# A change to a kernel

A Trainium2 kernel in raw Bass. Each change is traced through the code before it is run; then its result is given, and at the end why.

## The inputs

From the reference program:

~~~python
kernel_name = 'mk_recurrent_d1_jaxref_r4_1e742a'
~~~

The reference program's inputs, by name, type and shape:

~~~text
L0_attn_hidden_states: float32 [8, 512, 256]
L0_attn_Wq: float32 [256, 256]
L0_attn_bq: float32 [256]
L0_attn_Wk: float32 [256, 256]
L0_attn_bk: float32 [256]
L0_attn_Wv: float32 [256, 256]
L0_attn_bv: float32 [256]
L0_attn_dist_emb: float32 [511, 16]
L0_attn_Wo: float32 [256, 256]
L0_attn_bo: float32 [256]
L0_attn_ln_gamma: float32 [256]
L0_attn_ln_beta: float32 [256]
L0_ffn_g1: float32 [256]
L0_ffn_be1: float32 [256]
L0_ffn_mix_w: float32 [256, 256]
L0_ffn_mix_b: float32 [256]
L0_ffn_g2: float32 [256]
L0_ffn_be2: float32 [256]
L0_ffn_router_w: float32 [256, 8]
L0_ffn_w1: float32 [8, 256, 1024]
L0_ffn_b1: float32 [8, 1024]
L0_ffn_w2: float32 [8, 1024, 256]
L0_ffn_b2: float32 [8, 256]
~~~

## The kernel

This version passes the check below. Parts that the changes do not touch are left out, as marked.

~~~python
from contextlib import ExitStack
import concourse.bass as bass
from concourse import mybir
F32 = mybir.dt.float32
BF16 = mybir.dt.bfloat16
I32 = mybir.dt.int32
ALU = mybir.AluOpType
ACT = mybir.ActivationFunctionType
AX = mybir.AxisListType
P = 128
B, S, E = 8, 512, 256
H, D = 16, 16
M_POS = 256
NE, F = 8, 1024
TOPK = 2
BH = B * H
ST = S // P
NT = B * ST
KC = E // P
FC = F // P
DA = D + 1
PARTS = 3
PAIRS = [(0, 0), (0, 1), (1, 0), (1, 1), (0, 2), (2, 0)]
KS = D * len(PAIRS)
WIN = 2 * S
# ... lines 26 to 38 stand in the diff
    def did(self, ins):
        ins.then_inc(self.sem, 1)
        self.n += 1
    def settle(self):
        wait(self.eng, self.sem, self.base + self.n)
    def settle_apart(self):
        self.settle()
        self.eng.memset(self.spare, 0.0)
def paired(eng, n, first, second):
    first(0, 0)
    with eng.Fori(0, (n - 2) // 2) as i:
# ... lines 50 to 58 left out
def inverse_sqrt(nc, step, var, eps, work):
    ve, a, y = (work[:, i] for i in range(3))
    step.did(nc.vector.tensor_scalar(ve, var, eps, None, ALU.add))
    step.settle()
    step.did(nc.vector.tensor_scalar(a.bitcast(I32), ve.bitcast(I32), 1, None, ALU.logical_shift_right))
    step.settle()
    step.did(nc.vector.tensor_scalar(y.bitcast(I32), a.bitcast(I32), -1, 0x5F3759DF, ALU.mult, ALU.add))
    step.settle()
    for _ in range(3):
        step.did(nc.vector.tensor_tensor(a, y, y, ALU.mult))
        step.settle()
        step.did(nc.vector.tensor_tensor(a, a, ve, ALU.mult))
        step.settle()
        step.did(nc.vector.tensor_scalar(a, a, -0.5, 1.5, ALU.mult, ALU.add))
        step.settle()
        step.did(nc.vector.tensor_tensor(y, y, a, ALU.mult))
        step.settle()
NORM_STEPS = 3 * ST + 15
def normalize(nc, step, src, dst, eps, stats):
# ... lines 78 to 83 left out
    step.settle()
    inverse_sqrt(nc, step, mv[:, :, 1], eps, work)
    for i in range(ST):
        step.did(nc.vector.tensor_scalar(dst[:, i], src[:, i], mv[:, i, 0:1], work[:, 2, i:i + 1], ALU.subtract, ALU.mult))
    step.settle()
def prep(nc, t, keep):
# ... lines 90 to 97 stand in the diff
        vec = sb("vecs", [P, len(VECS), E])
        V = {n: vec[:, i, :] for i, n in enumerate(VECS)}
        wq, wk, wv, mix = (sb(n, [P, KC, E]) for n in ("wq_sb", "wk_sb", "wv_sb", "mix_sb"))
        rw = sb("router_sb", [P, KC, NE])
        b2 = sb("b2_sb", [NE, E])
# ... lines 103 to 115 left out
        xnT = sb("xnT", [P, 2, KC, S])
        n1T = sb("n1T", [P, 2, KC, S])
        qk32 = sb("qk32", [P, 4, S])
        qkr = sb("qkr", [P, 4, S])
        part = [sb(f"part{i}", [P, 4, S], BF16) for i in range(PARTS)]
        va = sb("va", [P, ST, H, DA])
        zero = sb("zero", [P, 1])
        s_zero = sem("zero_set")
        n2 = sb("n2", [P, ST, E])
        n2T = sb("n2T", [P, KC, S])
        pr = sb("probs8", [P, ST, NE])
        rest = sb("rest8", [P, ST, NE])
        top = sb("top8", [P, ST, 8])
        m8 = sb("m8", [P, ST, 1])
        cb = sb("cb", [P, ST, NE])
        cT = sb("cT", [NE, S])
        s_const, s_xb_st, s_va_st, s_n2_st, s_part_st = (sem(n) for n in (
            "const_loaded", "xb_stored", "va_stored", "n2T_stored", "parts_stored"))
        s_x = [sem(f"x_loaded{i}") for i in range(2)]
        s_one, s_tab = sem("ones_set"), sem("tab_steps")
        s_d1, s_d2, s_d3 = sem("dve_first"), sem("dve_second"), sem("dve_router")
        s_xn, s_n1 = sem("xn_ready"), sem("n1_ready")
        s_pool = sem("pool_steps")
        s_tx, s_tn, s_qkp, s_vmp = sem("xn_turned"), sem("n1_turned"), sem("qk_product"), sem("vmix_product")
        s_cx, s_cn, s_qk = sem("xnT_copied"), sem("n1T_copied"), sem("qk_copied")
        s_vu, s_mu = sem("v_taken"), sem("mix_taken")
        s_n2, s_t2, s_c2, s_lg = sem("n2_ready"), sem("n2_turned"), sem("n2T_copied"), sem("logits_ready")
        s_sh, s_ex, s_cb = sem("logits_shifted"), sem("exp8_done"), sem("comb_ready")
        s_ct, s_cc, s_b2p, s_b2u = sem("comb_turned"), sem("combT_copied"), sem("b2_product"), sem("b2_added")
        NCONST = 12
        POOL_N = 6
        spare = sb("spare", [P, 1])
        block = ctx.enter_context(nc.Block())
        @block.sync
        def _(sp):
            sp.dma_start(ident[:], t["ident"]).then_inc(s_const, 16)
            for dst, src in ((wq, "Wq"), (wk, "Wk"), (wv, "Wv"), (mix, "mix_w"), (rw, "router_w")):
                sp.dma_start(dst[:], t[src].rearrange("(k p) n -> p k n", p=P)).then_inc(s_const, 16)
            sp.dma_start(vec[:], t["vecs"].partition_broadcast(P)).then_inc(s_const, 16)
            sp.dma_start(b2[:], t["b2"]).then_inc(s_const, 16)
            sp.dma_start(bqk[:], t["bqk"]).then_inc(s_const, 16)
            sp.dma_start(mask[:], t["mask"]).then_inc(s_const, 16)
            for i, name in enumerate(("tabq", "tabk")):
                sp.dma_start(tab32[:, i], t[name]).then_inc(s_const, 16)
            def load(g, par):
# ... lines 161 to 180 stand in the diff
                    load(g + 1, 1 - par)
# ... lines 182 to 206 stand in the diff
                step.did(nc.gpsimd.tensor_tensor(qkr[:], qk32[:], part[0][:], ALU.subtract))
                step.settle()
                step.did(nc.gpsimd.tensor_tensor(part[1][:], qkr[:], zeros, ALU.add))
                step.settle()
                step.did(nc.gpsimd.tensor_tensor(part[2][:], qkr[:], part[1][:], ALU.subtract))
# ... lines 212 to 242 stand in the diff
                tab.settle()
                tab.did(nc.vector.scalar_tensor_tensor(tmp32[:], tabh[:], mask[:, 0:1], tab32[:, i], ALU.mult, ALU.add))
                tab.settle()
                tab.did(nc.vector.tensor_copy(tabh[:], tmp32[:]))
                tab.settle()
                tab.did(nc.vector.scalar_tensor_tensor(dst[:], tabh[:], mask[:, 1:2], tmp32[:], ALU.mult, ALU.add))
            split_table(tabq, 0)
            tab.settle()
            split_table(tabk, 1)
            tab.settle()
            D1 = 2 * NORM_STEPS + 2
            def norm(step, src, dst, stats):
# ... lines 255 to 261 stand in the diff
                nc.vector.memset(spare[:], 0.0).then_inc(s_xn, 1)
                norm(step, xn[:, par], n1r, stats1)
                wait(dve, s_tn, (g - 1) * KC)
                step.did(nc.vector.tensor_tensor(n1r[:], n1r[:], over_tiles(V["g1"], ST), ALU.mult))
                step.settle()
                step.did(nc.vector.tensor_tensor(n1[:, par], n1r[:], over_tiles(V["be1"], ST), ALU.add))
# ... lines 268 to 277 stand in the diff
                    nc.vector.tensor_tensor(n1[:, par, i], n1[:, par, i], pv[:, E:2 * E], ALU.add).then_inc(s_mu, 1)
            D2 = 2 + NORM_STEPS + 2
# ... lines 280 to 287 stand in the diff
                step.settle()
                step.did(nc.vector.tensor_copy(x1, n2[:]))
                norm(step, n2, n1[:, par], stats2)
                step.did(nc.vector.tensor_tensor(n1[:, par], n1[:, par], over_tiles(V["g2"], ST), ALU.mult))
                step.settle()
                step.did(nc.vector.tensor_tensor(n2[:], n1[:, par], over_tiles(V["be2"], ST), ALU.add))
# ... lines 294 to 305 stand in the diff
                r.settle()
                r.did(nc.vector.tensor_tensor(pr[:], pr[:], m8[:].to_broadcast([P, ST, NE]), ALU.mult))
# ... lines 308 to 310 left out
                r.settle()
# ... lines 312 to 315 left out
                r.settle()
                r.did(nc.vector.tensor_tensor(cb[:], pr[:], rest[:], ALU.subtract))
                r.settle()
# ... lines 319 to 355 stand in the diff
                        nc.tensor.matmul(bank[6 + i % 2][:, 0:E], xnT[:, par, k, i * P:(i + 1) * P], wv[:, k],
                                         start=(k == 0), stop=(k == KC - 1))
                    for k in range(KC):
                        last = nc.tensor.matmul(bank[6 + i % 2][:, E:2 * E], n1T[:, par, k, i * P:(i + 1) * P],
# ... lines 360 to 382 stand in the diff
                last.then_inc(s_b2p, 1)
            paired(pe, B, first, second)
def experts(nc, t, keep):
# ... lines 386 to 393 stand in the diff
        rl = [ctx.enter_context(nc.psum_tensor(f"rl{i}", [P, 2, 512], F32)) for i in range(2)]
        w1 = [sb(f"w1_{i}", [P, KC, F]) for i in range(2)]
        w2 = [sb(f"w2_{i}", [P, FC, E]) for i in range(2)]
        b1 = sb("b1_sb", [P, NE, FC])
        tok = sb("tok", [P, B, KC, S])
        hid = sb("hid", [P, FC, S])
        stack = [sb(f"stack{i}", [KS, BH, LB], BF16) for i in range(2)]
        rel = sb("rel", [P, 4, 4, S])
        s_b1 = sem("b1_loaded")
        s_w = [sem(f"w_loaded{i}") for i in range(2)]
        s_st = [sem(f"stack_loaded{i}") for i in range(2)]
        s_tok = sem("tok_loaded")
        s_up, s_h, s_dn, s_y = sem("up_done"), sem("hid_ready"), sem("down_done"), sem("y_added")
        s_rm, s_ra, s_rv = sem("rel_done"), sem("rel_by_act"), sem("rel_by_dve")
        s_rs = [sem(f"rel_stored{i}") for i in range(4)]
        GH = B // 2
        block = ctx.enter_context(nc.Block())
        def steps(eng, body):
            with eng.Fori(0, NE // 2) as e2:
                for par in range(2):
                    for half in range(2):
                        with eng.Fori(0, GH) as gi:
                            body(e2 * 2 + par, e2, par, half, gi)
        def number(e, half, gi):
            return e * (2 * GH) + half * GH + gi
        @block.sync
        def _(sp):
            def body(e, e2, par, half, gi):
# ... lines 422 to 436 stand in the diff
        def _(act):
            def load_weights(e, par):
                wait(act, s_dn, (e - 1) * (2 * GH * ST))
                act.dma_start(w1[par][:], t["w1"][bass.ds(e, 1)].rearrange("o (k p) f -> p (o k) f", p=P)).then_inc(s_w[par], 16)
                act.dma_start(w2[par][:], t["w2"][bass.ds(e, 1)].rearrange("o (k p) d -> p (o k) d", p=P)).then_inc(s_w[par], 16)
            def load_stack(e, half):
                wait(act, s_rm, (e * 2 - 1 + half) * (GH * FC))
                for i, pair in enumerate(PAIRS):
                    src = (t["qparts"], t["kparts"])[half][pair[0]]
                    src = src.rearrange("b (h d) s -> d (b h) s", d=D)[:, :, bass.ds(e * LB, LB)]
                    act.dma_start(stack[half][i * D:(i + 1) * D], src).then_inc(s_st[half], 16)
            def turn(e, par, last=False):
                load_stack(e, 1)
                with act.Fori(0, GH) as gi:
                    body(e, None, par, 0, gi)
                if not last:
                    load_weights(e + 1, 1 - par)
                    load_stack(e + 1, 0)
                with act.Fori(0, GH) as gi:
                    body(e, None, par, 1, gi)
            def body(e, e2, par, half, gi):
# ... lines 458 to 472 stand in the diff
            turn(NE - 2, 0)
            turn(NE - 1, 1, last=True)
        @block.vector
        def _(dve):
            def body(e, e2, par, half, gi):
                n = number(e, half, gi)
# ... lines 479 to 505 stand in the diff
                    last.then_inc(s_up, 1)
                    who = (s_ra, s_rv)[f % 2]
                    wait(pe, who, n * 4 + f // 2)
                    for u in range(2):
                        i = gi * RU + (f * 2 + u)
                        lhs = stack[half][:, :, bass.ds(i, 1)].rearrange("p h o -> p (h o)")
                        rhs = tab[:, bass.ds(first - (f * 2 + u), S)]
                        last = nc.tensor.matmul(rl[f % 2][:, u], lhs, rhs, start=True, stop=True)
                    last.then_inc(s_rm, 1)
                for i in range(ST):
# ... lines 516 to 533 stand in the diff
        sc = [ctx.enter_context(nc.psum_tensor(f"sc{i}", [P, S], F32)) for i in range(2)]
        pt = [ctx.enter_context(nc.psum_tensor(f"pt{i}", [P, S], F32)) for i in range(2)]
        cx = [ctx.enter_context(nc.psum_tensor(f"cx{i}", [P, S], F32)) for i in range(2)]
        wo_ps = [ctx.enter_context(nc.psum_tensor(f"wo_ps{i}", [P, S], F32)) for i in range(2)]
        wo = sb("wo_sb", [P, NG, E])
# ... lines 539 to 551 left out
        cT = sb("ctxT", [P, NG, S])
# ... lines 553 to 557 left out
        s_const = sem("consts_loaded")
        s_rq = [sem(f"rq_loaded{i}") for i in range(2)]
        s_rk = [sem(f"rk_loaded{i}") for i in range(2)]
        s_qkv = [sem(f"qkv_loaded{i}") for i in range(2)]
        s_zero = sem("ctx_zeroed")
        s_sc, s_su = sem("scores_done"), sem("scores_taken")
        s_d = sem("dve_max_steps")
        s_nb, s_e = sem("neg_max_ready"), sem("exp_done")
        s_pt, s_pa, s_pd = sem("probs_turned"), sem("probsT_by_act"), sem("probsT_by_dve")
        s_pv, s_cs, s_bc, s_n = sem("ctx_done"), sem("ctx_copied"), sem("sums_spread"), sem("norm_steps")
        s_wo, s_h, s_f = sem("wo_done"), sem("out_norm_steps"), sem("final_steps")
        s_xl, s_g, s_out = sem("x_reloaded"), sem("gate_ready"), sem("out_stored")
        RQ0 = ST
        PV0 = 1
        NQKV = 2 * len(PAIRS) + 1
        spare = sb("att_spare", [P, ST + 1])
        pad = sb("pool_spare", [P, 2])
        s_pad = sem("pool_spare_set")
        block = ctx.enter_context(nc.Block())
        @block.sync
        def _(sp):
            sp.dma_start(wo[:], t["wo"]).then_inc(s_const, 16)
            sp.dma_start(sel[:], t["sel"]).then_inc(s_const, 16)
            sp.dma_start(gb[:], t["vecs"][VECS.index("ln_gamma"):VECS.index("ln_beta") + 1].partition_broadcast(P)).then_inc(s_const, 16)
# ... lines 582 to 588 stand in the diff
                            sp.dma_start(dst[i][n * D:(n + 1) * D], src[:, hg * HG:(hg + 1) * HG]).then_inc(s_qkv[i], 16)
                    src = t["va"][bass.ds(b * S, S)].rearrange("(t p) h d -> p t (h d)", p=P)
# ... lines 591 to 624 stand in the diff
                for h in range(H):
                    hg, j = h // HG, h % HG
                    if h < H - 1:
# ... lines 628 to 630 left out
                    rest(b, h, hg, j)
                after_batch(b)
            with eng.Fori(0, B - 1) as b:
                batch(b, False)
            batch(B - 1, True)
        @block.scalar
        def _(act):
# ... lines 638 to 650 stand in the diff
            def batch(b, last):
                for h in range(H):
                    rest(b, h, h // HG, h % HG)
                    if h < H - 1:
                        score(b, h + 1, (h + 1) // HG, (h + 1) % HG)
                    elif not last:
                        score(b + 1, 0, 0, 0)
                gate(b)
            score(0, 0, 0, 0)
            with act.Fori(0, B - 1) as b:
                batch(b, False)
            batch(B - 1, True)
        @block.vector
        def _(dve):
            for i in range(2):
                nc.vector.memset(cx[i][:], 0.0).then_inc(s_zero, 1)
# ... lines 667 to 705 stand in the diff
        def _(pe):
# ... lines 707 to 723 stand in the diff
                    nc.tensor.matmul(sc[i % 2][:], qs[g2][:, j, i * P:(i + 1) * P], ks[g2][:, j], start=False,
# ... lines 725 to 731 stand in the diff
                    for i in range(ST):
                        last = nc.tensor.transpose(pt[r % 2][:, i * P:(i + 1) * P], sm[:, j % 2, i, r * P:(r + 1) * P], ident[:])
# ... lines 734 to 756 stand in the diff
                                                wo[:, k], start=(k == 0), stop=(k == NG - 1), skip_group_check=True)
                    if i % 2:
                        last.then_inc(s_wo, 1)
            rounds(pe, score, rest, after_batch)
def program(nc, t):
    with ExitStack() as ctx:
        def sb(name, shape, dt=F32):
            return ctx.enter_context(nc.sbuf_tensor(name, shape, dt))
        keep = {
            "ident": sb("ident", [P, P]),
            "acc": sb("acc", [P, NT, E]),
            "comb": sb("comb", [P, NT, NE]),
# ... lines 769 to 822 left out
~~~

## The check

Each version is built for the chip and then run in the instruction-level simulator with its race detector on. The run must end, and the outputs must be finite and agree with the reference within bounds. A version can fail by a data race, a semaphore race, a deadlock, NaN or inf, wrong values, a read of memory that it has not written, or a refusal by the build. The simulator fills memory that was never written with NaN and refuses most reads of bytes that still belong to an earlier tile.

## Change 1, to the kernel above

~~~diff
--- before.py
+++ after.py
@@ -26,13 +26,17 @@
 LB = 64
 RU = 16
 PITCH = S * S + 1024
+ONE = 1
 EPS_LN, EPS_ATT = 1e-5, 1e-12
 SM_SCALE = float(D) ** -0.5
 VECS = ["bv", "bo", "mix_b", "g1", "be1", "g2", "be2", "ln_gamma", "ln_beta"]
+def start_at_one(eng, sems):
+    for s in sems:
+        eng.sem_inc(s, ONE)
 def wait(eng, sem, value):
     if isinstance(value, int) and value <= 0:
         return
-    eng.wait_ge(sem, value)
+    eng.wait_ge(sem, value + ONE)
 class Steps:
     def __init__(self, eng, sem, base, spare=None):
         self.eng, self.sem, self.base, self.n, self.spare = eng, sem, base, 0, spare
@@ -90,8 +94,10 @@
     with ExitStack() as ctx:
         def sb(name, shape, dt=F32):
             return ctx.enter_context(nc.sbuf_tensor(name, shape, dt))
+        sems = []
         def sem(name):
-            return ctx.enter_context(nc.semaphore(name))
+            sems.append(ctx.enter_context(nc.semaphore(name)))
+            return sems[-1]
         ident = keep["ident"]
         acc, comb, tabq, tabk = keep["acc"], keep["comb"], keep["tabq"], keep["tabk"]
         bank = [ctx.enter_context(nc.psum_tensor(f"prep_bank{i}", [P, 512], F32)) for i in range(8)]
@@ -161,20 +167,20 @@
                 wait(sp, s_xn, g - 1)
                 sp.dma_start(xs[:, par], t["x"][bass.ds(g * S, S)].rearrange("(t p) e -> p t e", p=P)).then_inc(s_x[par], 16)
             def store(g, par):
-                sp.wait_ge(s_pool, g * POOL_N + 1)
+                sp.wait_ge(s_pool, g * POOL_N + 1 + ONE)
                 sp.dma_start(t["xnbo"][bass.ds(g * S, S)].rearrange("(t p) e -> p t e", p=P), xb[:]).then_inc(s_xb_st, 16)
-                sp.wait_ge(s_pool, g * POOL_N + POOL_N)
+                sp.wait_ge(s_pool, g * POOL_N + POOL_N + ONE)
                 for i in range(PARTS):
                     for c in range(4):
                         dst = (t["qparts"], t["kparts"])[c // 2]
                         dst = dst[i, bass.ds(g, 1)].rearrange("o (c p) s -> (o c) p s", c=2)[c % 2]
                         sp.dma_start(dst, part[i][:, c]).then_inc(s_part_st, 16)
-                sp.wait_ge(s_vu, (g + 1) * ST)
+                sp.wait_ge(s_vu, (g + 1) * ST + ONE)
                 sp.dma_start(t["va"][bass.ds(g * S, S)].rearrange("(t p) h d -> p t (h d)", p=P),
                              va[:].rearrange("p t h d -> p t (h d)")).then_inc(s_va_st, 16)
             def second(g, par):
                 dst = t["flatT"][bass.ds(g * P, P)]
-                sp.wait_ge(s_c2, (g + 1) * KC)
+                sp.wait_ge(s_c2, (g + 1) * KC + ONE)
                 sp.dma_start(dst, n2T[:]).then_inc(s_n2_st, 16)
             def first(g, par):
                 if not (isinstance(g, int) and g == B - 1):
@@ -182,25 +188,26 @@
                 store(g, par)
             load(0, 0)
             paired(sp, B, first, second)
-            sp.wait_ge(s_xb_st, 16 * B)
-            sp.wait_ge(s_part_st, 16 * B * PARTS * 4)
-            sp.wait_ge(s_va_st, 16 * B)
-            sp.wait_ge(s_n2_st, 16 * B)
+            sp.wait_ge(s_xb_st, 16 * B + ONE)
+            sp.wait_ge(s_part_st, 16 * B * PARTS * 4 + ONE)
+            sp.wait_ge(s_va_st, 16 * B + ONE)
+            sp.wait_ge(s_n2_st, 16 * B + ONE)
         @block.gpsimd
         def _(pool):
+            start_at_one(pool, sems)
             nc.gpsimd.memset(va[:], 1.0).then_inc(s_one, 1)
             nc.gpsimd.memset(zero[:], 0.0).then_inc(s_zero, 1)
-            pool.wait_ge(s_zero, 1)
+            pool.wait_ge(s_zero, 1 + ONE)
             zeros = zero[:].unsqueeze(2).to_broadcast([P, 4, S])
-            pool.wait_ge(s_const, 16 * NCONST)
+            pool.wait_ge(s_const, 16 * NCONST + ONE)
             def first(g, par):
                 step = Steps(pool, s_pool, g * POOL_N)
-                pool.wait_ge(s_xn, g + 1)
+                pool.wait_ge(s_xn, g + 1 + ONE)
                 wait(pool, s_xb_st, 16 * g)
                 step.did(nc.gpsimd.tensor_tensor(xb[:], xn[:, par], over_tiles(V["bo"], ST), ALU.add))
                 wait(pool, s_n2, g - 1)
                 step.did(nc.gpsimd.tensor_tensor(xm[:, par], xn[:, par], over_tiles(V["mix_b"], ST), ALU.add))
-                pool.wait_ge(s_qk, 4 * (g + 1))
+                pool.wait_ge(s_qk, 4 * (g + 1) + ONE)
                 wait(pool, s_part_st, 16 * PARTS * 4 * g)
                 step.did(nc.gpsimd.tensor_tensor(part[0][:], qk32[:], zeros, ALU.add))
                 step.settle()
@@ -212,31 +219,31 @@
             paired(pool, B, first, lambda g, par: None)
         @block.scalar
         def _(act):
-            act.wait_ge(s_const, 16 * NCONST)
+            act.wait_ge(s_const, 16 * NCONST + ONE)
             def first(g, par):
                 for k in range(KC):
-                    act.wait_ge(s_tx, (g * KC) + k + 1)
+                    act.wait_ge(s_tx, (g * KC) + k + 1 + ONE)
                     nc.scalar.copy(xnT[:, par, k], bank[k][:]).then_inc(s_cx, 1)
                 for k in range(KC):
-                    act.wait_ge(s_tn, (g * KC) + k + 1)
+                    act.wait_ge(s_tn, (g * KC) + k + 1 + ONE)
                     nc.scalar.copy(n1T[:, par, k], bank[2 + k][:]).then_inc(s_cn, 1)
                 wait(act, s_pool, g * POOL_N)
                 for c in range(4):
-                    act.wait_ge(s_qkp, g * 4 + c + 1)
+                    act.wait_ge(s_qkp, g * 4 + c + 1 + ONE)
                     nc.scalar.activation(qk32[:, c], bank[4 + c % 2][:], ACT.Identity, bias=bqk[:, c:c + 1]).then_inc(s_qk, 1)
             def second(g, par):
                 wait(act, s_n2_st, 16 * g)
                 for k in range(KC):
-                    act.wait_ge(s_t2, g * KC + k + 1)
+                    act.wait_ge(s_t2, g * KC + k + 1 + ONE)
                     nc.scalar.copy(n2T[:, k], bank[k][:]).then_inc(s_c2, 1)
-                act.wait_ge(s_sh, g + 1)
+                act.wait_ge(s_sh, g + 1 + ONE)
                 nc.scalar.activation(pr[:], pr[:], ACT.Exp).then_inc(s_ex, 1)
-                act.wait_ge(s_ct, g + 1)
+                act.wait_ge(s_ct, g + 1 + ONE)
                 nc.scalar.copy(cT[:], bank[3][0:NE, :]).then_inc(s_cc, 1)
             paired(act, B, first, second)
         @block.vector
         def _(dve):
-            dve.wait_ge(s_const, 16 * NCONST)
+            dve.wait_ge(s_const, 16 * NCONST + ONE)
             tab = Steps(dve, s_tab, 0)
             def split_table(dst, i):
                 tab.did(nc.vector.tensor_copy(tabh[:], tab32[:, i]))
@@ -255,7 +262,7 @@
                 normalize(nc, step, src, dst, EPS_LN, stats)
             def first(g, par):
                 step = Steps(dve, s_d1, g * D1, spare[:])
-                dve.wait_ge(s_x[par], (g + 2 - par) * 8)
+                dve.wait_ge(s_x[par], (g + 2 - par) * 8 + ONE)
                 wait(dve, s_pool, (g - 1) * POOL_N)
                 wait(dve, s_tx, (g - 1) * KC)
                 norm(step, xs[:, par], xn[:, par], stats1)
@@ -268,10 +275,10 @@
                 step.settle()
                 nc.vector.memset(spare[:], 0.0).then_inc(s_n1, 1)
                 wait(dve, s_va_st, 16 * g)
-                dve.wait_ge(s_one, 1)
-                dve.wait_ge(s_pool, g * POOL_N + 2)
-                for i in range(ST):
-                    dve.wait_ge(s_vmp, g * ST + i + 1)
+                dve.wait_ge(s_one, 1 + ONE)
+                dve.wait_ge(s_pool, g * POOL_N + 2 + ONE)
+                for i in range(ST):
+                    dve.wait_ge(s_vmp, g * ST + i + 1 + ONE)
                     pv = bank[6 + i % 2]
                     nc.vector.tensor_tensor(va[:, i, :, 0:D], pv[:, 0:E].rearrange("p (h d) -> p h d", h=H),
                                             V["bv"].rearrange("p (h d) -> p h d", h=H), ALU.add).then_inc(s_vu, 1)
@@ -280,8 +287,8 @@
             D3 = 7 + 2 * ST
             def second(g, par):
                 step = Steps(dve, s_d2, g * D2, spare[:])
-                dve.wait_ge(s_mu, (g + 1) * ST)
-                dve.wait_ge(s_pool, g * POOL_N + 2)
+                dve.wait_ge(s_mu, (g + 1) * ST + ONE)
+                dve.wait_ge(s_pool, g * POOL_N + 2 + ONE)
                 x1 = acc[:, bass.ds(g * ST, ST)]
                 wait(dve, s_t2, g * KC)
                 step.did(nc.vector.tensor_tensor(n2[:], n1[:, par], xm[:, par], ALU.add))
@@ -294,12 +301,12 @@
                 step.settle()
                 nc.vector.memset(spare[:], 0.0).then_inc(s_n2, 1)
                 r = Steps(dve, s_d3, g * D3, spare[:])
-                dve.wait_ge(s_lg, g + 1)
+                dve.wait_ge(s_lg, g + 1 + ONE)
                 lg = bank[2][:, 0:ST * NE].rearrange("p (t e) -> p t e", t=ST)
                 r.did(nc.vector.tensor_reduce(m8[:], lg, AX.X, ALU.max))
                 r.settle()
                 nc.vector.tensor_tensor(pr[:], lg, m8[:].to_broadcast([P, ST, NE]), ALU.subtract).then_inc(s_sh, 1)
-                dve.wait_ge(s_ex, g + 1)
+                dve.wait_ge(s_ex, g + 1 + ONE)
                 r.did(nc.vector.tensor_reduce(m8[:], pr[:], AX.X, ALU.add))
                 r.settle()
                 r.did(nc.vector.reciprocal(m8[:], m8[:]))
@@ -319,37 +326,37 @@
                 r.did(nc.vector.tensor_copy(comb[:, bass.ds(g * ST, ST)], cb[:]))
                 r.settle()
                 nc.vector.memset(spare[:], 0.0).then_inc(s_cb, 1)
-                dve.wait_ge(s_b2p, g + 1)
+                dve.wait_ge(s_b2p, g + 1 + ONE)
                 for i in range(2):
                     a2 = acc[:, bass.ds(g * ST + i * 2, 2)]
                     nc.vector.tensor_tensor(a2, a2, bank[4 + i][:].rearrange("p (t e) -> p t e", t=2),
                                             ALU.add).then_inc(s_b2u, 1)
             paired(dve, B, first, second)
-            dve.wait_ge(s_b2u, 2 * B)
+            dve.wait_ge(s_b2u, 2 * B + ONE)
         @block.tensor
         def _(pe):
-            pe.wait_ge(s_const, 16 * NCONST)
+            pe.wait_ge(s_const, 16 * NCONST + ONE)
             def turn(dst, src, done):
                 for k in range(KC):
                     for i in range(ST):
                         last = nc.tensor.transpose(dst[k][:, i * P:(i + 1) * P], src[:, i, k * P:(k + 1) * P], ident[:])
                     last.then_inc(done, 1)
             def first(g, par):
-                pe.wait_ge(s_xn, g + 1)
+                pe.wait_ge(s_xn, g + 1 + ONE)
                 turn(bank[0:2], xn[:, par], s_tx)
-                pe.wait_ge(s_n1, g + 1)
+                pe.wait_ge(s_n1, g + 1 + ONE)
                 turn(bank[2:4], n1[:, par], s_tn)
-                pe.wait_ge(s_cx, KC * (g + 1))
+                pe.wait_ge(s_cx, KC * (g + 1) + ONE)
                 wait(pe, s_b2u, 2 * (g - 1))
                 for c in range(4):
                     if c >= 2:
-                        pe.wait_ge(s_qk, g * 4 + c - 1)
+                        pe.wait_ge(s_qk, g * 4 + c - 1 + ONE)
                     w = (wq, wk)[c // 2]
                     for k in range(KC):
                         last = nc.tensor.matmul(bank[4 + c % 2][:], w[:, k, (c % 2) * P:(c % 2 + 1) * P],
                                                 xnT[:, par, k], start=(k == 0), stop=(k == KC - 1))
                     last.then_inc(s_qkp, 1)
-                pe.wait_ge(s_cn, KC * (g + 1))
+                pe.wait_ge(s_cn, KC * (g + 1) + ONE)
                 for i in range(ST):
                     wait(pe, s_mu, g * ST + i - 1)
                     for k in range(KC):
@@ -360,23 +367,23 @@
                                                 mix[:, k], start=(k == 0), stop=(k == KC - 1))
                     last.then_inc(s_vmp, 1)
             def second(g, par):
-                pe.wait_ge(s_n2, g + 1)
+                pe.wait_ge(s_n2, g + 1 + ONE)
                 turn(bank[0:2], n2, s_t2)
-                pe.wait_ge(s_c2, KC * (g + 1))
+                pe.wait_ge(s_c2, KC * (g + 1) + ONE)
                 for i in range(ST):
                     for k in range(KC):
                         last = nc.tensor.matmul(bank[2][:, i * NE:(i + 1) * NE], n2T[:, k, i * P:(i + 1) * P],
                                                 rw[:, k], start=(k == 0), stop=(k == KC - 1))
                 last.then_inc(s_lg, 1)
-                pe.wait_ge(s_cb, g + 1)
+                pe.wait_ge(s_cb, g + 1 + ONE)
                 for i in range(ST):
                     last = nc.tensor.transpose(bank[3][0:NE, i * P:(i + 1) * P], cb[:, i], ident[:])
                 last.then_inc(s_ct, 1)
-                pe.wait_ge(s_cc, g + 1)
+                pe.wait_ge(s_cc, g + 1 + ONE)
                 if isinstance(g, int) and g == B - 1:
-                    pe.wait_ge(s_qk, 4 * B)
+                    pe.wait_ge(s_qk, 4 * B + ONE)
                 else:
-                    pe.wait_ge(s_qk, (g + 2) * 4)
+                    pe.wait_ge(s_qk, (g + 2) * 4 + ONE)
                 for i in range(ST):
                     last = nc.tensor.matmul(bank[4 + i // 2][:, (i % 2) * E:(i % 2 + 1) * E], cT[:, i * P:(i + 1) * P],
                                             b2[:], start=True, stop=True)
@@ -386,8 +393,10 @@
     with ExitStack() as ctx:
         def sb(name, shape, dt=F32):
             return ctx.enter_context(nc.sbuf_tensor(name, shape, dt))
+        sems = []
         def sem(name):
-            return ctx.enter_context(nc.semaphore(name))
+            sems.append(ctx.enter_context(nc.semaphore(name)))
+            return sems[-1]
         acc, comb, tabq, tabk = keep["acc"], keep["comb"], keep["tabq"], keep["tabk"]
         up = [ctx.enter_context(nc.psum_tensor(f"up{i}", [P, 512], F32)) for i in range(2)]
         dn = [ctx.enter_context(nc.psum_tensor(f"dn{i}", [P, 512], F32)) for i in range(2)]
@@ -422,15 +431,16 @@
                 n = number(e, half, gi)
                 dst = (t["relq"], t["relk"])[half]
                 for j in range(4):
-                    sp.wait_ge(s_ra, n * 4 + j + 1)
-                    sp.wait_ge(s_rv, n * 4 + j + 1)
+                    sp.wait_ge(s_ra, n * 4 + j + 1 + ONE)
+                    sp.wait_ge(s_rv, n * 4 + j + 1 + ONE)
                     at = (e * LB + gi * RU + j * 4) * S
                     sp.dma_start(dst[:, bass.ds(at, 4 * S)], rel[:, j].rearrange("p u s -> p (u s)")).then_inc(s_rs[j], 16)
             steps(sp, body)
             for j in range(4):
-                sp.wait_ge(s_rs[j], 16 * NE * 2 * GH)
+                sp.wait_ge(s_rs[j], 16 * NE * 2 * GH + ONE)
         @block.gpsimd
         def _(pool):
+            start_at_one(pool, sems)
             pool.dma_start(b1[:], t["b1"]).then_inc(s_b1, 16)
             pool.dma_start(tok[:], t["flatT"].rearrange("(b p) k s -> p b k s", p=P)).then_inc(s_tok, 16)
         @block.scalar
@@ -458,15 +468,15 @@
                 n = number(e, half, gi)
                 for j in range(4):
                     for f in (2 * j, 2 * j + 1):
-                        act.wait_ge(s_up, n * FC + f + 1)
+                        act.wait_ge(s_up, n * FC + f + 1 + ONE)
                         nc.scalar.activation(hid[:, f], up[f % 2][:], ACT.Silu,
                                              bias=b1[:, bass.ds(e, 1), f:f + 1].rearrange("p a b -> p (a b)")).then_inc(s_h, 1)
-                    act.wait_ge(s_rm, n * FC + 2 * j + 1)
-                    act.wait_ge(s_rs[j], n * 16)
+                    act.wait_ge(s_rm, n * FC + 2 * j + 1 + ONE)
+                    act.wait_ge(s_rs[j], n * 16 + ONE)
                     nc.scalar.copy(rel[:, j, 0:2], rl[0][:]).then_inc(s_ra, 1)
             load_weights(0, 0)
             load_stack(0, 0)
-            act.wait_ge(s_b1, 16)
+            act.wait_ge(s_b1, 16 + ONE)
             with act.Fori(0, NE // 2 - 1) as e2:
                 for par in range(2):
                     turn(e2 * 2 + par, par)
@@ -479,27 +489,27 @@
                 g = gi + half * GH
                 wait(dve, s_y, n * ST)
                 for j in range(4):
-                    dve.wait_ge(s_rm, n * 8 + 2 * j + 2)
+                    dve.wait_ge(s_rm, n * 8 + 2 * j + 2 + ONE)
                     wait(dve, s_rs[j], n * 16)
                     nc.vector.tensor_copy(rel[:, j, 2:4], rl[1][:]).then_inc(s_rv, 1)
                 for i in range(ST):
-                    dve.wait_ge(s_dn, n * ST + i + 1)
+                    dve.wait_ge(s_dn, n * ST + i + 1 + ONE)
                     a1 = acc[:, bass.ds(g * ST + i, 1)].rearrange("p o e -> p (o e)")
                     c1 = comb[:, bass.ds(g * ST + i, 1), bass.ds(e, 1)].rearrange("p a b -> p (a b)")
                     nc.vector.scalar_tensor_tensor(a1, dn[i % 2][:, 0:E], c1, a1, ALU.mult, ALU.add).then_inc(s_y, 1)
             steps(dve, body)
-            dve.wait_ge(s_y, NE * NT)
+            dve.wait_ge(s_y, NE * NT + ONE)
         @block.tensor
         def _(pe):
             def body(e, e2, par, half, gi):
                 n = number(e, half, gi)
                 tab = (tabq, tabk)[half]
                 first = pe.snap((S - 1) - e * LB - gi * RU)
-                pe.wait_ge(s_w[par], e2 * 32 + 32)
-                pe.wait_ge(s_st[half], (e + 1) * 16 * len(PAIRS))
+                pe.wait_ge(s_w[par], e2 * 32 + 32 + ONE)
+                pe.wait_ge(s_st[half], (e + 1) * 16 * len(PAIRS) + ONE)
                 for f in range(FC):
                     if f >= 2:
-                        pe.wait_ge(s_h, n * FC + f - 1)
+                        pe.wait_ge(s_h, n * FC + f - 1 + ONE)
                     for k in range(KC):
                         last = nc.tensor.matmul(up[f % 2][:], w1[par][:, k, f * P:(f + 1) * P],
                                                 tok[:, bass.ds(gi + half * GH, 1), k].rearrange("p o s -> p (o s)"), start=(k == 0), stop=(k == KC - 1))
@@ -516,18 +526,20 @@
                     wait(pe, s_y, n * ST + max(i - 1, 0))
                     for f in range(FC):
                         if i == 0:
-                            pe.wait_ge(s_h, n * FC + f + 1)
+                            pe.wait_ge(s_h, n * FC + f + 1 + ONE)
                         last = nc.tensor.matmul(dn[i % 2][:, 0:E], hid[:, f, i * P:(i + 1) * P], w2[par][:, f],
                                                 start=(f == 0), stop=(f == FC - 1))
                     last.then_inc(s_dn, 1)
-            pe.wait_ge(s_tok, 16)
+            pe.wait_ge(s_tok, 16 + ONE)
             steps(pe, body)
 def attention(nc, t, keep):
     with ExitStack() as ctx:
         def sb(name, shape, dt=F32):
             return ctx.enter_context(nc.sbuf_tensor(name, shape, dt))
+        sems = []
         def sem(name):
-            return ctx.enter_context(nc.semaphore(name))
+            sems.append(ctx.enter_context(nc.semaphore(name)))
+            return sems[-1]
         ident, acc = keep["ident"], keep["acc"]
         HG = 4
         NG = H // HG
@@ -582,7 +594,7 @@
             with sp.Fori(0, B) as b:
                 for hg in range(NG):
                     i = hg % 2
-                    sp.wait_ge(s_pv, b * NG + (hg - 1 + PV0))
+                    sp.wait_ge(s_pv, b * NG + (hg - 1 + PV0) + ONE)
                     for dst, name, side in ((qs, "qparts", 0), (ks, "kparts", 1)):
                         for n, pair in enumerate(PAIRS):
                             src = t[name][pair[side], bass.ds(b, 1)].rearrange("o (h d) s -> d (o h) s", d=D)
@@ -591,34 +603,35 @@
                     sp.dma_start(vs[i][:], src[:, :, hg * HG * DA:(hg + 1) * HG * DA]).then_inc(s_qkv[i], 16)
                     for j in range(HG):
                         n = b * H + (hg * HG + j)
-                        sp.wait_ge(s_sc, n * ST)
-                        sp.wait_ge(s_su, n * ST)
+                        sp.wait_ge(s_sc, n * ST + ONE)
+                        sp.wait_ge(s_su, n * ST + ONE)
                         for dst, name, done in ((rk, "relk", s_rk), (rq, "relq", s_rq)):
                             src = t[name][bass.ds(n, 1), 0:S * S].rearrange("o (t p s) -> p (o t) s", p=P, s=S)
                             sp.dma_start(dst[j % 2][:], src).then_inc(done[j % 2], 16)
         @block.gpsimd
         def _(pool):
+            start_at_one(pool, sems)
             nc.gpsimd.memset(pad[:, 0:1], 0.0).then_inc(s_pad, 1)
-            pool.wait_ge(s_pad, 1)
-            pool.wait_ge(s_const, 48)
+            pool.wait_ge(s_pad, 1 + ONE)
+            pool.wait_ge(s_const, 48 + ONE)
             with pool.Fori(0, B) as b:
-                pool.wait_ge(s_f, b * 5)
+                pool.wait_ge(s_f, b * 5 + ONE)
                 pool.dma_start(xo[:], t["xnbo"][bass.ds(b * S, S)].rearrange("(t p) e -> p t e", p=P)).then_inc(s_xl, 16)
                 pool.dma_start(xx[:], t["x"][bass.ds(b * S, S)].rearrange("(t p) e -> p t e", p=P)).then_inc(s_xl, 16)
                 step = Steps(pool, s_f, b * 5)
-                pool.wait_ge(s_h, (b + 1) * (2 + NORM_STEPS))
+                pool.wait_ge(s_h, (b + 1) * (2 + NORM_STEPS) + ONE)
                 step.did(nc.gpsimd.tensor_tensor(oo[:], oo[:], over_tiles(gb[:, 0], ST), ALU.mult))
                 step.settle()
                 step.did(nc.gpsimd.tensor_tensor(oo[:], oo[:], over_tiles(gb[:, 1], ST), ALU.add))
                 step.settle()
-                pool.wait_ge(s_g, b + 1)
+                pool.wait_ge(s_g, b + 1 + ONE)
                 step.did(nc.gpsimd.tensor_tensor(oo[:], oo[:], acc[:, bass.ds(b * ST, ST)], ALU.mult))
                 step.settle()
                 step.did(nc.gpsimd.tensor_tensor(oo[:], oo[:], xx[:], ALU.add))
                 step.settle()
                 step.did(nc.gpsimd.tensor_tensor(pad[:, 1:2], pad[:, 0:1], pad[:, 0:1], ALU.add))
                 pool.dma_start(t["out"][bass.ds(b * S, S)].rearrange("(t p) e -> p t e", p=P), oo[:]).then_inc(s_out, 16)
-            pool.wait_ge(s_out, 16 * B)
+            pool.wait_ge(s_out, 16 * B + ONE)
         def rounds(eng, score, rest, after_batch):
             score(0, 0, 0, 0)
             def batch(b, last):
@@ -638,13 +651,13 @@
             def score(b, h, hg, j):
                 head = b * H + h
                 for i in range(ST):
-                    act.wait_ge(s_nb, head + 1)
+                    act.wait_ge(s_nb, head + 1 + ONE)
                     nc.scalar.activation(sm[:, j % 2, i], sm[:, j % 2, i], ACT.Exp, bias=nb[:, j % 2, i:i + 1],
                                          scale=SM_SCALE).then_inc(s_e, 1)
             def rest(b, h, hg, j):
                 head = b * H + h
                 for i in range(0, ST, 2):
-                    act.wait_ge(s_pt, head * ST + i + 1)
+                    act.wait_ge(s_pt, head * ST + i + 1 + ONE)
                     nc.scalar.copy(pT[:, j, i], pt[0][:]).then_inc(s_pa, 1)
             def gate(b):
                 nc.scalar.activation(acc[:, bass.ds(b * ST, ST)], acc[:, bass.ds(b * ST, ST)], ACT.Silu).then_inc(s_g, 1)
@@ -667,39 +680,39 @@
             def score(b, h, hg, j):
                 head = b * H + h
                 step = Steps(dve, s_d, head * ST)
-                dve.wait_ge(s_rq[j % 2], (b * (H // 2) + (h // 2 + 1)) * 16)
+                dve.wait_ge(s_rq[j % 2], (b * (H // 2) + (h // 2 + 1)) * 16 + ONE)
                 wait(dve, s_pt, (head - 1) * ST)
                 for i in range(ST):
-                    dve.wait_ge(s_sc, head * ST + (i + 1 + RQ0))
+                    dve.wait_ge(s_sc, head * ST + (i + 1 + RQ0) + ONE)
                     nc.vector.memset(spare[:, i:i + 1], 0.0)
                     nc.vector.tensor_tensor_reduce(sm[:, j % 2, i], sc[i % 2][:], rq[j % 2][:, i], 1.0, -3.0e38,
                                                    ALU.add, ALU.max, mx[:, j % 2, i:i + 1]).then_inc(s_su, 1)
-                dve.wait_ge(s_su, head * ST + (ST + RQ0))
+                dve.wait_ge(s_su, head * ST + (ST + RQ0) + ONE)
                 nc.vector.tensor_scalar(nb[:, j % 2], mx[:, j % 2], -SM_SCALE, None, ALU.mult).then_inc(s_nb, 1)
             def rest(b, h, hg, j):
                 head = b * H + h
                 for i in range(1, ST, 2):
-                    dve.wait_ge(s_pt, head * ST + i + 1)
+                    dve.wait_ge(s_pt, head * ST + i + 1 + ONE)
                     nc.vector.tensor_copy(pT[:, j, i], pt[1][:]).then_inc(s_pd, 1)
                 if j == HG - 1:
                     group = b * NG + hg
                     step = Steps(dve, s_n, group * 2)
-                    dve.wait_ge(s_pv, group + (1 + PV0))
+                    dve.wait_ge(s_pv, group + (1 + PV0) + ONE)
                     nc.vector.tensor_copy(cs[:], cx[hg % 2][:]).then_inc(s_cs, 1)
-                    dve.wait_ge(s_bc, group + 1)
+                    dve.wait_ge(s_bc, group + 1 + ONE)
                     step.did(nc.vector.reciprocal(rc[:], wo_ps[0][:]))
                     step.settle()
-                    dve.wait_ge(s_wo, b * 2)
+                    dve.wait_ge(s_wo, b * 2 + ONE)
                     step.did(nc.vector.tensor_tensor(cT[:, hg], cs[:], rc[:], ALU.mult))
             def after_batch(b):
                 step = Steps(dve, s_h, b * (2 + NORM_STEPS), spare[:, ST:ST + 1])
-                dve.wait_ge(s_xl, (b + 1) * 32)
+                dve.wait_ge(s_xl, (b + 1) * 32 + ONE)
                 for i in range(2):
-                    dve.wait_ge(s_wo, b * 2 + i + 1)
+                    dve.wait_ge(s_wo, b * 2 + i + 1 + ONE)
                     step.did(nc.vector.tensor_tensor(hh[:, 2 * i:2 * i + 2], wo_ps[i][:].rearrange("p (t e) -> p t e", t=2),
                                                      xo[:, 2 * i:2 * i + 2], ALU.add))
                 step.settle()
-                dve.wait_ge(s_out, b * 16)
+                dve.wait_ge(s_out, b * 16 + ONE)
                 normalize(nc, step, hh, oo, EPS_ATT, stats)
             rounds(dve, score, rest, after_batch)
         @block.tensor
@@ -707,17 +720,17 @@
             pe.sem_inc(s_sc, RQ0)
             pe.sem_inc(s_su, RQ0)
             pe.sem_inc(s_pv, PV0)
-            pe.wait_ge(s_const, 48)
-            pe.wait_ge(s_zero, 2)
+            pe.wait_ge(s_const, 48 + ONE)
+            pe.wait_ge(s_zero, 2 + ONE)
             def score(b, h, hg, j):
                 head = b * H + h
                 g2 = hg % 2
-                pe.wait_ge(s_rk[j % 2], (b * (H // 2) + (h // 2 + 1)) * 16)
+                pe.wait_ge(s_rk[j % 2], (b * (H // 2) + (h // 2 + 1)) * 16 + ONE)
                 if j == 0:
-                    pe.wait_ge(s_qkv[g2], (b * 2 + (hg // 2 + 1)) * (16 * NQKV))
+                    pe.wait_ge(s_qkv[g2], (b * 2 + (hg // 2 + 1)) * (16 * NQKV) + ONE)
                 for i in range(ST):
                     if not (isinstance(head, int) and head == 0 and i < 2):
-                        pe.wait_ge(s_su, head * ST + (i - 1 + RQ0))
+                        pe.wait_ge(s_su, head * ST + (i - 1 + RQ0) + ONE)
                     for r in range(ST):
                         nc.tensor.matmul(sc[i % 2][:, r * P:(r + 1) * P], rk[j % 2][:, r, i * P:(i + 1) * P], ident[:],
                                          start=(r == 0), stop=False, is_transpose=True, skip_group_check=True)
@@ -725,7 +738,7 @@
                                      stop=True, skip_group_check=True).then_inc(s_sc, 1)
             def rest(b, h, hg, j):
                 head = b * H + h
-                pe.wait_ge(s_e, (head + 1) * ST)
+                pe.wait_ge(s_e, (head + 1) * ST + ONE)
                 for r in range(ST):
                     who, at = (s_pa, s_pd)[r % 2], head * (ST // 2) + r // 2
                     wait(pe, who, at)
@@ -734,23 +747,23 @@
                     last.then_inc(s_pt, 1)
                 if j == HG - 1:
                     group = b * NG + hg
-                    pe.wait_ge(s_pa, (head + 1) * (ST // 2))
-                    pe.wait_ge(s_pd, (head + 1) * (ST // 2))
+                    pe.wait_ge(s_pa, (head + 1) * (ST // 2) + ONE)
+                    pe.wait_ge(s_pd, (head + 1) * (ST // 2) + ONE)
                     if hg > 0:
-                        pe.wait_ge(s_n, (group - 1) * 2)
+                        pe.wait_ge(s_n, (group - 1) * 2 + ONE)
                     for r in range(ST):
                         for k in range(HG):
                             last = nc.tensor.matmul(cx[hg % 2][32 * k:32 * k + DA], vs[hg % 2][:, r, k * DA:(k + 1) * DA],
                                                     pT[:, k, r], start=(r == 0), stop=(r == ST - 1), skip_group_check=True)
                     last.then_inc(s_pv, 1)
-                    pe.wait_ge(s_cs, group + 1)
+                    pe.wait_ge(s_cs, group + 1 + ONE)
                     if hg == 0:
-                        pe.wait_ge(s_h, b * (2 + NORM_STEPS))
+                        pe.wait_ge(s_h, b * (2 + NORM_STEPS) + ONE)
                     else:
-                        pe.wait_ge(s_n, group * 2)
+                        pe.wait_ge(s_n, group * 2 + ONE)
                     nc.tensor.matmul(wo_ps[0][:], sel[:], cs[:], start=True, stop=True).then_inc(s_bc, 1)
             def after_batch(b):
-                pe.wait_ge(s_n, (b + 1) * (NG * 2))
+                pe.wait_ge(s_n, (b + 1) * (NG * 2) + ONE)
                 for i in range(ST):
                     for k in range(NG):
                         last = nc.tensor.matmul(wo_ps[i // 2][:, (i % 2) * E:(i % 2 + 1) * E], cT[:, k, i * P:(i + 1) * P],
~~~

### Trace

1. Hunks in diff order.
 - Constants: `ONE = 1`, new `start_at_one` (a `sem_inc` of 1 on every semaphore in a list), and `wait` now asks for `value + ONE`.
 - `prep`, `experts` and `attention`: `sem` also appends each handle to `sems`.
 - `prep` sync, gpsimd, scalar, vector and tensor: every `wait_ge` threshold gains `ONE`. The Pool queue begins with `start_at_one(pool, sems)`.
 - `experts`: the same on all its queues, with Pool again the raiser. Semaphores touched include `s_rs`, `s_ra`, `s_rv`, `s_up`, `s_rm`, `s_h`, `s_dn`, `s_y`.
 - `attention`: the same. PE keeps `sem_inc(s_sc, RQ0)`, `sem_inc(s_su, RQ0)` and `sem_inc(s_pv, PV0)`.
 No buffer, bank, shape or index changes.

2. Are all semaphores created before Pool uses the list? In `prep`, `zero_set`, `const_loaded` through `b2_added` are made above `nc.Block()`. In `experts` the printed ones end with `s_rs`, and in `attention` with `s_pad`. Each list is local to its function. `sems` is complete when the Pool body is traced, so each handle gets one increment.

3. Is any wait left unshifted? All printed direct `wait_ge` lines take `+ ONE`, and `Steps.settle` goes through `wait`. The early return tests the unshifted value: `wait(dve, s_tx, (g - 1) * KC)` at g=0 gives -2 and returns. At g=1 as a static number it gives 0 and returns. With a loop register, g=1 gives threshold 1, met once Pool has raised the semaphore. At g=2 it is 2+1=3. Unprinted regions are unchanged, so they hold no edited wait; direct waits inside them cannot be checked.

4. Can the new start deadlock? `start_at_one` is first on Pool, with no wait ahead of it. Pool then does the memset of `zero` and `pool.wait_ge(s_zero, 1 + ONE)`: 1 from the start plus 1 from the memset is 2. `s_const` ends at 12*16+1=193, the threshold. `s_part_st` ends at 16*8*12+1=1537, equal to the final wait. In `experts`, `s_rs[j]` ends at 16*8*2*4+1=1025, again equal. In `attention`, `s_zero` reaches 3 for `2 + ONE`. No cycle appears.

5. Can the extra unit let a wait pass too early in value? Once Pool's unit has arrived, both sides are one higher, so the old condition holds exactly. Before it arrives, a threshold v+1 needs v+1 real increments, which is stricter than before. In both states at least v real increments exist. Numerical damage or an unwritten read does not follow from this.

6. Which increments meet each wait? Full-total waits are unambiguous: `s_const >= 193` needs all twelve DMAs and Pool's unit. Intermediate waits differ. ACT in `prep` does `act.wait_ge(s_tx, (g * KC) + k + 1 + ONE)`: at g=0, k=0 the threshold is 2. The producers are PE in `turn(bank[0:2], xn[:, par], s_tx)`, which posts `last.then_inc(done, 1)` for k=0 and again for k=1 with no wait between, and Pool's `eng.sem_inc(s, ONE)`.
 - Pool first: value 1, then PE's k=0 makes 2, and the wait opens on Pool's unit and PE's first.
 - Pool late: PE's k=0 and k=1 make 2, and the wait opens with Pool's unit absent.
 Two different sets of increments meet the same wait.

7. Does an earlier wait order Pool's `s_tx` unit before PE's? PE first passes `pe.wait_ge(s_const, 16 * NCONST + ONE)`, which requires Pool's unit on `s_const`. It then passes `pe.wait_ge(s_xn, g + 1 + ONE)`, threshold 2 at g=0, which needs DVE's one and Pool's one. In creation order `s_const` precedes `s_xn`, and `s_xn` precedes `s_pool` and then `s_tx`. Pool walks the list in that order, so its `s_tx` unit comes after both units that PE is known to have seen. DVE's `Steps` waits on `s_tab` and `s_d1` concern handles created before `s_xn` too. No printed line orders Pool's raise of `s_tx` before PE's transposes. The Trainium skill's overview says engines have their own streams, run in parallel, and synchronise only through semaphores. Timing makes Pool early in practice, but nothing guarantees it.

8. Is the ambiguity isolated? `s_qkp` shows it again: PE posts c=0 and c=1 without a wait on `s_qk` (`if c >= 2`), and ACT waits for `g * 4 + c + 1 + ONE` = 2. Pool + c=0, or c=0 + c=1, can meet that. `s_tn` has the same shape, its two posts coming from `turn(bank[2:4], ...)`.

9. Are single-producer settles affected? `step.settle()` after n steps asks for n+1. DVE does not issue step n+1 until it passes, so only n own units plus Pool's unit can meet it. A late Pool just delays DVE. These close by count.

10. `experts`: `act.wait_ge(s_up, n * FC + f + 1 + ONE)` at n=0, f=0 asks for 2. PE posts for f=0 and f=1 before its first `s_h` wait (`if f >= 2`), so Pool's unit is interchangeable with PE's second. Pool's unit on `s_b1` orders ACT only after that handle, which is created before `s_up`.

11. `attention`: `sp.wait_ge(s_sc, n * ST + ONE)` at n=0 is 1, which PE's `sem_inc(s_sc, RQ0)` of 4 or Pool's 1 each meets. At n=1 it is 5: 4 plus Pool's 1, or 4 plus PE's first score matmul. `s_pv` at b=0, hg=0 asks for 1 and has PE's 1 or Pool's 1. In the old code `s_sc` and `s_pv` came from PE alone. `s_su` mixed PE and DVE, but DVE's increments followed `s_sc`, whose count followed PE's `sem_inc` lines, so they were ordered. Pool's new unit has no such chain.

12. DMA semaphores: `s_x[0]` waits at (0+2)*8+1=17, needing the DMA's 16 and Pool's 1. The DMA rules in the Trainium skill say such a semaphore must be 0 at first DMA use and be waited on in multiples of 16. Here neither is kept. Whether the builder enforces that is not shown, so a refusal is possible but not derived. All 16 real units are still required, so partly landed data is not admitted.

13. Weighing. Numerically every wait stays safe, and no deadlock or memory hazard was derived. The fault present on every schedule's ordering graph is the unordered Pool increment on semaphores with intermediate waits. It comes first in `prep`, where ACT's `s_tx >= 2` can be met by two different sets. A checker of semaphore ordering should report this before any output comparison. A pass would rest on Pool's raises landing earliest and the checker accepting that. The forecast is a semaphore race.

Verdict before the run: it fails with a semaphore race (chance of passing: 24 in 100).

### Result

The version failed with a semaphore race.

~~~text
SemaphoreRace: Activation (I-435) waits for semaphore $116 xn_turned >= 2, which can be met by Pool (I-297) (incremented it to 1), PE (I-1862) (incremented it to 2) and also by PE (I-1862) (incremented it to 2), PE (I-1866) (incremented it to 3): on hardware the wait may pass after either.
~~~

## Trying a fix

Steps 6 and 7 found it: `$116 xn_turned >= 2` is met by Pool's I-297 plus PE's I-1862, or by PE's I-1862 and I-1866. Every other queue's increments must follow Pool's raises, except full-total `s_zero`; `experts` and `attention` need this too, including PE's `sem_inc` lines.

~~~diff
--- before.py
+++ after.py
@@ -155,4 +155,5 @@
         @block.sync
         def _(sp):
+            sp.wait_ge(s_one, 1 + ONE)
             sp.dma_start(ident[:], t["ident"]).then_inc(s_const, 16)
             for dst, src in ((wq, "Wq"), (wk, "Wk"), (wv, "Wv"), (mix, "mix_w"), (rw, "router_w")):
@@ -475,7 +476,7 @@
                     act.wait_ge(s_rs[j], n * 16 + ONE)
                     nc.scalar.copy(rel[:, j, 0:2], rl[0][:]).then_inc(s_ra, 1)
+            act.wait_ge(s_b1, 16 + ONE)
             load_weights(0, 0)
             load_stack(0, 0)
-            act.wait_ge(s_b1, 16 + ONE)
             with act.Fori(0, NE // 2 - 1) as e2:
                 for par in range(2):
@@ -589,4 +590,5 @@
         @block.sync
         def _(sp):
+            sp.wait_ge(s_pad, 1 + ONE)
             sp.dma_start(wo[:], t["wo"]).then_inc(s_const, 16)
             sp.dma_start(sel[:], t["sel"]).then_inc(s_const, 16)
@@ -718,4 +720,5 @@
         @block.tensor
         def _(pe):
+            pe.wait_ge(s_pad, 1 + ONE)
             pe.sem_inc(s_sc, RQ0)
             pe.sem_inc(s_su, RQ0)
~~~

`s_one`, `s_b1` and `s_pad` reach their thresholds only after Pool's raises. In `prep`, `s_const` carries that order to PE, ACT and DVE; in `experts`, `s_tok` already gives it to PE, and `s_rm` to DVE. Pool reaches the awaited increments without waiting, so no cycle appears. `s_zero` in `attention` is awaited only at its full 3. A second fault in left-out lines remains possible, but the printed waits favour a pass. Chance of passing: 84 in 100.

The patched version stopped with an error in the simulator.

~~~text
RuntimeError: Attempt to update semaphore #136 b1_loaded in software dma but it must start at 0 and instead its value is 1
~~~

### A second try, on top of the first

The run no longer reports the `xn_turned` race, but the first try left a second fault, raised as a possibility in step 12. Pool's `start_at_one(pool, sems)` in `experts` takes semaphore #136, `b1_loaded`, to 1, and the next line issues `pool.dma_start(b1[:], t["b1"])` with `then_inc(s_b1, 16)`. A DMA issued from Pool is a software DMA, and its semaphore must start at 0. `s_tok` has the same slip, and in `attention` so have `s_xl` and `s_out`. The DMAs in `prep` come from `sp`, whose raised semaphores were not refused. The repair must leave those four at 0 and remove `ONE` from their five waits: 16 for `s_b1` and `s_tok`, 32 per batch for `s_xl`, 16 per batch for both `s_out` waits. All others keep the new start.

~~~diff
--- before.py
+++ after.py
@@ -442,5 +442,5 @@
         @block.gpsimd
         def _(pool):
-            start_at_one(pool, sems)
+            start_at_one(pool, [s for s in sems if s is not s_b1 and s is not s_tok])
             pool.dma_start(b1[:], t["b1"]).then_inc(s_b1, 16)
             pool.dma_start(tok[:], t["flatT"].rearrange("(b p) k s -> p b k s", p=P)).then_inc(s_tok, 16)
@@ -476,5 +476,5 @@
                     act.wait_ge(s_rs[j], n * 16 + ONE)
                     nc.scalar.copy(rel[:, j, 0:2], rl[0][:]).then_inc(s_ra, 1)
-            act.wait_ge(s_b1, 16 + ONE)
+            act.wait_ge(s_b1, 16)
             load_weights(0, 0)
             load_stack(0, 0)
@@ -532,5 +532,5 @@
                                                 start=(f == 0), stop=(f == FC - 1))
                     last.then_inc(s_dn, 1)
-            pe.wait_ge(s_tok, 16 + ONE)
+            pe.wait_ge(s_tok, 16)
             steps(pe, body)
 def attention(nc, t, keep):
@@ -613,5 +613,5 @@
         @block.gpsimd
         def _(pool):
-            start_at_one(pool, sems)
+            start_at_one(pool, [s for s in sems if s is not s_xl and s is not s_out])
             nc.gpsimd.memset(pad[:, 0:1], 0.0).then_inc(s_pad, 1)
             pool.wait_ge(s_pad, 1 + ONE)
@@ -634,5 +634,5 @@
                 step.did(nc.gpsimd.tensor_tensor(pad[:, 1:2], pad[:, 0:1], pad[:, 0:1], ALU.add))
                 pool.dma_start(t["out"][bass.ds(b * S, S)].rearrange("(t p) e -> p t e", p=P), oo[:]).then_inc(s_out, 16)
-            pool.wait_ge(s_out, 16 * B + ONE)
+            pool.wait_ge(s_out, 16 * B)
         def rounds(eng, score, rest, after_batch):
             score(0, 0, 0, 0)
@@ -709,5 +709,5 @@
             def after_batch(b):
                 step = Steps(dve, s_h, b * (2 + NORM_STEPS), spare[:, ST:ST + 1])
-                dve.wait_ge(s_xl, (b + 1) * 32 + ONE)
+                dve.wait_ge(s_xl, (b + 1) * 32)
                 for i in range(2):
                     dve.wait_ge(s_wo, b * 2 + i + 1 + ONE)
@@ -715,5 +715,5 @@
                                                      xo[:, 2 * i:2 * i + 2], ALU.add))
                 step.settle()
-                dve.wait_ge(s_out, b * 16 + ONE)
+                dve.wait_ge(s_out, b * 16)
                 normalize(nc, step, hh, oo, EPS_ATT, stats)
             rounds(dve, score, rest, after_batch)
~~~

The four semaphores of Pool's own DMAs start at 0, with thresholds equal to their real counts. Pool still issues `b1` and `tok` after its raises, so `s_b1` at 16 and `s_tok` at 16 keep the order the first try needs, and `s_pad` is untouched. A printed wait left with `ONE` on one of the four would deadlock; none is seen. A race in `attention` that the stop hid remains the main risk, and a pass is likely. Chance of passing: 87 in 100.

The patched version passed the check.

The pass confirms both causes: Pool's raises now precede the posts that raced, and Pool's own DMAs start from 0; the patched version was not run on a chip. "`experts` and `attention` need this too" is false for `experts`: PE's 17 on `s_tok` and ACT's on `s_b1` already ordered the posts that follow those waits, and PE awaits ACT's earlier DMAs on `s_w[0]` and `s_st[0]` at 33 and 97, all that can have arrived by then, Pool's unit included. So the ACT move adds order not shown necessary. Nor is `s_zero` the only exception: the posts on `s_const` are also awaited only at full totals in the printed lines, and the rule alone does not make them follow the raises. The patch gives up early DMA issue on Sync and ACT, and the new start on four semaphores.

## Why change 1 failed

The rule: an increment that a wait did not count is safe when it is ordered after the wait or after the increments that the wait counted. PE's k=1 post on `s_tx` had neither order against a wait met by Pool's unit with k=0, or by both of PE's posts. Before the change PE alone posted to `s_tx`, in its own program order, so each count had one meaning.

The second rule comes from the run: a semaphore that a software DMA raises must start at 0, before the first such DMA. `s_xl` and `s_out` then count up over later DMAs, and the patched version passed.

On a chip this wait would do no harm: either set contains the k=0 post, the only one the copy of `bank[0]` needs, and a late Pool only delays. The message says that the wait may pass after either, which is compatible. The Trainium skill's DMA rule that a semaphore be 0 at first DMA use is a separate matter. The patched version still raises `s_const` to 1 first.

The trace in hindsight. The forecast was right; steps 6 and 7 decided it, down to the wait that the message names.

Step 8 is false for `s_qkp` ("Pool + c=0, or c=0 + c=1"): PE first passes `s_cx` >= 3, ACT has posted only 2, so Pool's `s_cx` unit is in, and `s_qkp` is raised before it. `s_tn` stands.

Step 10 is false ("interchangeable with PE's second"; "orders ACT only after that handle"): 17 on `s_tok` or `s_b1` needs 16 from a Pool DMA issued after the whole list.

Step 11's `s_sc` doubt holds and is gone in the patched version, where PE waits on `s_pad` before its `sem_inc` lines; not run alone. Step 12's refusal came, in the simulator and for `s_b1`, a Pool DMA; `s_x[0]`, the step's own example, is raised by a Sync DMA and was not refused. Step 3 left unseen waits open.

To carry over. When an offset is added to semaphores from another engine's queue, check for each intermediate wait that the first post beyond those it is meant to count is ordered after the wait, or after the offset and the posts that it counts; follow the producer's earlier waits along the raising order, including DMAs issued after the raises. Leave out of the offset every semaphore that a software DMA raises.
